# A change to a kernel

A Trainium2 kernel in Tile for eight cores. Each change is traced through the code before it is run; then its result is given, and at the end why.

## The inputs

From the reference program:

~~~python
kernel_name = 'mk_adaln_d1_jaxref_r8_f36996'
_drawn_inputs = setup_float32
def setup_float32(seed: int=0):
    np.random.seed(seed)
    _w = jnp.asarray
    def _L0_attn_setup():
        import jax, jax.numpy as jnp
        import numpy as np
        NH = 16
        key = jax.random.key(0)
        ks = jax.random.split(key, 5)
        B, T, D = (2, 256, 256)
        scale = 0.02
        return {'x': jax.random.normal(ks[0], (B, T, D), dtype=jnp.float32), 'Wq': jax.random.normal(ks[1], (D, D), dtype=jnp.float32) * scale, 'Wk': jax.random.normal(ks[2], (D, D), dtype=jnp.float32) * scale, 'Wv': jax.random.normal(ks[3], (D, D), dtype=jnp.float32) * scale, 'Wo': jax.random.normal(ks[4], (D, D), dtype=jnp.float32) * scale}
    _L0_attn_in = _L0_attn_setup()
    def _L0_ffn_setup():
        import jax, jax.numpy as jnp
        import numpy as np
        TOP_K = 2
        key = jax.random.key(0)
        ks = jax.random.split(key, 5)
        B, S, D, F, E = (2, 128, 256, 512, 8)
        scale_in = 1.0 / np.sqrt(D)
        scale_f = 1.0 / np.sqrt(F)
        return {'hidden_states': jax.random.normal(ks[0], (B, S, D), dtype=jnp.float32), 'gate_w': jax.random.normal(ks[1], (D, E), dtype=jnp.float32) * scale_in, 'w1': jax.random.normal(ks[2], (E, D, F), dtype=jnp.float32) * scale_in, 'w3': jax.random.normal(ks[3], (E, D, F), dtype=jnp.float32) * scale_in, 'w2': jax.random.normal(ks[4], (E, F, D), dtype=jnp.float32) * scale_f}
    _L0_ffn_in = _L0_ffn_setup()
    _L0_c = _w((lambda *s: np.random.randn(*s).astype(np.float32) * 0.05)(4, 256))
    _L0_wmod = _w((lambda *s: np.random.randn(*s).astype(np.float32) * 0.05)(256, 6 * 256) * 256 ** (-0.5))
    _d = {'L0_attn_x': _L0_attn_in['x'], 'L0_attn_Wq': _L0_attn_in['Wq'], 'L0_attn_Wk': _L0_attn_in['Wk'], 'L0_attn_Wv': _L0_attn_in['Wv'], 'L0_attn_Wo': _L0_attn_in['Wo'], 'L0_ffn_gate_w': _L0_ffn_in['gate_w'], 'L0_ffn_w1': _L0_ffn_in['w1'], 'L0_ffn_w3': _L0_ffn_in['w3'], 'L0_ffn_w2': _L0_ffn_in['w2'], 'L0_c': _L0_c, 'L0_wmod': _L0_wmod}
    _x0 = _d['L0_attn_x']
    _d['L0_attn_x'] = jax.random.normal(jax.random.fold_in(jax.random.key(0), 1), (4, 512, 256), dtype=_x0.dtype)
    del _x0
    return _d
def setup_float32(seed=0):
    import zlib
    import numpy as np
    out = dict(_drawn_inputs(seed))
    spreads = {}
    factors = {'L0_attn_Wq': 8.0, 'L0_attn_Wk': 8.0, 'L0_attn_Wv': 8.0, 'L0_attn_Wo': 8.0}
    for name, (base, spread) in spreads.items():
        noise = np.random.default_rng([zlib.crc32(name.encode()), seed]).standard_normal(out[name].shape)
        drawn = base * np.exp(spread * noise) if base else spread * noise
        out[name] = jnp.asarray(drawn.astype(out[name].dtype))
    for name, factor in factors.items():
        out[name] = (out[name] * factor).astype(out[name].dtype)
    return out
def setup_inputs():
    return {k: jnp.asarray(v).astype(jnp.bfloat16) for k, v in setup_float32(0).items()}
~~~

## The kernel

This version passes the check below.

~~~python
import numpy as np
import ml_dtypes
import concourse.bass as bass
from concourse import mybir
F32 = mybir.dt.float32
BF16 = mybir.dt.bfloat16
ACT = mybir.ActivationFunctionType
ALU = mybir.AluOpType
AX = mybir.AxisListType
NE = 8
def input_shard_spec():
    return {
        "L0_attn_x": (("core_a", "core_b"), None, None),
        "L0_c": (("core_a", "core_b"), None),
    }
def kernel(tc, ins, outs):
    nc = tc.nc
    x, c = ins["L0_attn_x"], ins["L0_c"]
    wq, wk, wv, wo = (ins["L0_attn_W" + n] for n in "qkvo")
    gw, w1, w3, w2 = (ins["L0_ffn_" + n] for n in ("gate_w", "w1", "w3", "w2"))
    wmod = ins["L0_wmod"]
    out = outs[0]
    p = np.arange(128)
    k32 = np.arange(32)
    cb = np.zeros((128, 456), np.float32)
    cb[:, 0:128] = np.eye(128)
    cb[:, 128:136] = np.arange(8)[None, :]
    cb[:, 136:264] = (p[:, None] < p[None, :])
    cb[:, 264:328] = np.arange(1, 65)[None, :]
    cbt = nc.inline_tensor(cb.astype(ml_dtypes.bfloat16), name="const_bf")
    ce = np.zeros((32, 11, 128), np.float32)
    for g in range(4):
        ce[:, g, :] = (p[None, :] == 32 * g + k32[:, None])
        ce[g, 4, :] = (p // 32 == g)
        ce[g, 5, :] = np.where(p >= 32 * (g + 1), -30000.0, 0.0)
    ce[:, 6, 0:32] = np.where(k32[None, :] > k32[:, None], -30000.0, 0.0)
    ce[:, 6, 32:64] = np.where(k32[None, :] < k32[:, None], -30000.0, 0.0)
    for par in range(2):
        ce[par, 7 + par, :] = -1.0
        ce[par, 9 + par, :] = -1.0
        for g in range(1, 4):
            ce[2 + g, 9 + par, :] = (p // 32 == g)
    cet = nc.inline_tensor(np.tile(ce.reshape(32, 11 * 128), (4, 1)).astype(ml_dtypes.bfloat16), name="const_mask")
    cf = np.zeros((2, 128, 6), np.float32)
    even = ((p // 16) % 2 == 0).astype(np.float32)
    for h in range(2):
        cf[h, :, 0] = 0.25 * even
        cf[h, :, 1] = 0.25 * (1 - even)
        cf[h, :, 2] = h
        cf[h, :, 3] = 1 - h
        cf[h, :, 4] = -30000.0 * (1 - h)
        cf[h, :, 5] = -30000.0 * h
    cft = nc.inline_tensor(cf.reshape(256, 6), name="const_f")
    h = nc.sync.snap(nc.sync.partition_id() % 2)
    ha = nc.scalar.snap(nc.scalar.partition_id() % 2)
    with (
        tc.sbuf_pool(name="sb", bufs=1) as sb,
        tc.sbuf_pool(name="wk", bufs=3) as wkp,
        tc.psum_pool(name="psA", bufs=6) as psA,
        tc.psum_pool(name="psB", bufs=2) as psB,
    ):
        def pa(dt=F32, n=512):
            return psA.tile([128, n], dt, name="pa", tag="a")
        def pb(shape, dt=F32):
            return psB.tile(shape, dt, name="pb", tag="b")
        dz = sb.tile([128, 512], BF16, name="dz")
        nc.vector.memset(dz[:], 0.0)
        def keep_warm(n, cols=512):
            t = pb([128, 512])
            for _ in range(n):
                nc.tensor.matmul(t[:, 0:cols], lhsT=dz[:, 0:128], rhs=dz[:, 0:cols], start=True, stop=True)
        xb = sb.tile([128, 4, 256], BF16, name="xb")
        cbs = sb.tile([128, 456], BF16, name="cbs")
        ces = sb.tile([128, 11, 128], BF16, name="ces")
        cfs = sb.tile([128, 6], F32, name="cfs")
        wn = sb.tile([128, 4, 2, 256], BF16, name="wn")
        cT = sb.tile([128, 2], BF16, name="cT")
        wm = sb.tile([128, 2, 1536], BF16, name="wm")
        gws = sb.tile([128, 2, 8], BF16, name="gws")
        xr = x[0]
        wmr = wmod.rearrange("(k p) n -> p k n", p=128)
        nc.gpsimd.dma_start(out=cbs[:], in_=cbt[:, :])
        nc.sync.dma_start(out=xb[:, 0, :], in_=xr[bass.ds(h * 128, 128), :])
        nc.scalar.dma_start(out=xb[:, 1, :], in_=xr[bass.ds((1 - ha) * 128, 128), :])
        nc.sync.dma_start(out=xb[:, 2, :], in_=xr[bass.ds((3 - h) * 128, 128), :])
        nc.scalar.dma_start(out=xb[:, 3, :], in_=xr[bass.ds((2 - 2 * ha) * 128, 128), :])
        nc.sync.dma_start(out=wn[:, 1], in_=wk.rearrange("(k p) i -> p k i", p=128))
        nc.scalar.dma_start(out=cT[:], in_=c[0, :].rearrange("(k p) -> p k", p=128))
        nc.sync.dma_start(out=wn[:, 0], in_=wq.rearrange("(k p) i -> p k i", p=128))
        nc.scalar.dma_start(out=wm[:, :, 0:512], in_=wmr[:, :, 0:512])
        nc.sync.dma_start(out=cfs[:], in_=cft[bass.ds(h * 128, 128), :])
        nc.sync.dma_start(out=wn[:, 2], in_=wv.rearrange("(k p) i -> p k i", p=128))
        nc.sync.dma_start(out=ces[:].rearrange("p a b -> p (a b)"), in_=cet[:, :])
        nc.gpsimd.dma_start(out=gws[:], in_=gw.rearrange("(k p) e -> p k e", p=128))
        nc.sync.dma_start(out=wm[:, :, 512:1536], in_=wmr[:, :, 512:1536])
        nc.sync.dma_start(out=wn[:, 3], in_=wo.rearrange("(k p) i -> p k i", p=128))
        w1s, w3s, w2s = [], [], []
        for e in range(NE):
            a = sb.tile([128, 2, 512], BF16, name=f"w1_{e}")
            b = sb.tile([128, 2, 512], BF16, name=f"w3_{e}")
            d = sb.tile([128, 4, 256], BF16, name=f"w2_{e}")
            nc.sync.dma_start(out=a[:], in_=w1[e].rearrange("(k p) f -> p k f", p=128))
            nc.sync.dma_start(out=b[:], in_=w3[e].rearrange("(k p) f -> p k f", p=128))
            nc.sync.dma_start(out=d[:], in_=w2[e].rearrange("(k p) f -> p k f", p=128))
            w1s.append(a); w3s.append(b); w2s.append(d)
        ident = cbs[:, 0:128]
        iota8 = cbs[:, 128:136]
        before = cbs[:, 136:264]
        iota64 = cbs[:, 264:328]
        order = tc.manual_schedule(engines={mybir.EngineType.PE, mybir.EngineType.DVE, mybir.EngineType.Activation, mybir.EngineType.Pool})
        order.__enter__()
        keep_warm(11)
        warm = sb.tile([128, 1], F32, name="warm")
        nc.gpsimd.memset(warm[:], 0.0)
        nc.scalar.activation(warm[:], warm[:], ACT.Tanh)
        th = sb.tile([128, 2], F32, name="th")
        sc = sb.tile([128, 2], BF16, name="sc")
        mod = sb.tile([128, 12], F32, name="mod")
        def mod_cols(js):
            modp = pb([128, 12])
            for j in js:
                for k in range(2):
                    nc.tensor.matmul(modp[:, j:j + 1], lhsT=wm[:, k, j * 128:(j + 1) * 128],
                                     rhs=sc[:, k:k + 1], start=(k == 0), stop=(k == 1))
            return modp
        wT = sb.tile([128, 4, 2, 256], BF16, name="wT")
        def wtrans_pe(w, src):
            t = pb([128, 2, 256], BF16)
            for k in range(2):
                for oc in range(2):
                    nc.tensor.transpose(t[:, k, oc * 128:(oc + 1) * 128],
                                        src[:, oc, k * 128:(k + 1) * 128], ident)
            return t
        def wtrans(w, src):
            nc.scalar.copy(wT[:, w], wtrans_pe(w, src)[:])
        Va = sb.tile([128, 4, 16, 17], BF16, name="Va")
        mt = sb.tile([128, 2, 2, 4, 32], BF16, name="mt")
        nc.gpsimd.memset(mt[:], 0.0)
        for g in range(1, 4):
            nc.gpsimd.memset(mt[0:32 * g, :, :, :, 2 + g], -30000.0)
        nc.gpsimd.memset(Va[:], 1.0)
        st = sb.tile([128, 4, 6], F32, name="st")
        mv = sb.tile([128, 4, 2], F32, name="mv")
        rs = sb.tile([128, 4], F32, name="rs")
        mhalf = sb.tile([128, 4], F32, name="mhalf")
        nc.gpsimd.memset(mhalf[:], -0.5)
        xn = sb.tile([128, 4, 256], BF16, name="xn")
        hT = sb.tile([128, 2, 512], BF16, name="hT")
        def rstd(dst, var, n):
            t = wkp.tile([128, n], F32, name="rt", tag=f"rt{n}")
            nc.vector.tensor_scalar(t[:], var, 1e-5, None, ALU.add)
            nc.gpsimd.tensor_tensor(dst, t[:], mhalf[:, 0:n], ALU.pow)
        def stats(i):
            nc.vector.bn_stats(st[:, i, :], xb[:, i, :])
            nc.vector.bn_aggr(mv[:, i, :], st[:, i, :])
        stats(0)
        stats(1)
        stats(2)
        stats(3)
        rstd(rs[:], mv[:, :, 1], 4)
        wtrans(1, wn[:, 1])
        nc.scalar.activation(th[:], cT[:], ACT.Tanh, scale=0.5)
        nc.vector.tensor_scalar(th[:], th[:], 0.5, 0.5, ALU.mult, ALU.add)
        nc.vector.tensor_tensor(sc[:], th[:], cT[:], ALU.mult)
        keep_warm(1)
        wtrans(0, wn[:, 0])
        keep_warm(1)
        modp = mod_cols(range(4))
        nmr = sb.tile([128, 4], F32, name="nmr")
        tps = [pa(BF16, 512) for _ in range(2)]
        nc.vector.scalar_tensor_tensor(nmr[:], mv[:, :, 0], -1.0, rs[:], ALU.mult, ALU.mult)
        nc.scalar.activation(xn[:, 1, :], xb[:, 1, :], ACT.Identity, scale=rs[:, 1:2], bias=nmr[:, 1:2])
        for i in (0, 2, 3):
            nc.vector.tensor_scalar(xn[:, i, :], xb[:, i, :], mv[:, i, 0:1], rs[:, i:i + 1], ALU.subtract, ALU.mult)
        nc.vector.tensor_copy(mod[:, 0:2], modp[:, 0:2])
        nc.vector.tensor_scalar(mod[:, 2:4], modp[:, 2:4], 1.0, None, ALU.add)
        keep_warm(1)
        for i in (0, 2, 1, 3):
            for k in range(2):
                nc.tensor.transpose(tps[k][:, i * 128:(i + 1) * 128], xn[:, i, k * 128:(k + 1) * 128], ident)
        wtrans_v = wtrans_pe(2, wn[:, 2])
        nc.vector.tensor_scalar(hT[:, 0, :], tps[0][:], mod[:, 2:3], mod[:, 0:1], ALU.mult, ALU.add)
        nc.scalar.activation(hT[:, 1, :], tps[1][:], ACT.Identity, scale=mod[:, 3:4], bias=mod[:, 1:2])
        hx = sb.tile([128, 2, 128], BF16, name="hx")
        def make_hx():
            nc.vector.tensor_scalar(hx[:], hT[:, :, 0:128], cfs[:, 2:3], None, ALU.mult)
            nc.vector.scalar_tensor_tensor(hx[:], hT[:, :, 256:384], cfs[:, 3:4], hx[:], ALU.mult, ALU.add)
        ih = sb.tile([128, 2, 128], BF16, name="ih")
        for i in range(2):
            nc.gpsimd.tensor_scalar(ih[:, i], ident, cfs[:, 2 + i:3 + i], None, ALU.mult)
        xc = sb.tile([128, 2, 256], BF16, name="xc")
        for i in range(2):
            nc.gpsimd.tensor_scalar(xc[:, i], xb[:, 2 * i, :], mv[:, 2 * i, 0:1], None, ALU.subtract)
        scb = sb.tile([128, 2, 128], BF16, name="scb")
        nc.gpsimd.tensor_copy(scb[:], sc[:].unsqueeze(2).to_broadcast([128, 2, 128]))
        KT = sb.tile([128, 2, 512], BF16, name="KT")
        Qm = sb.tile([128, 2, 2, 3, 128], BF16, name="Qm")
        Vx = sb.tile([128, 2, 272], BF16, name="Vx")
        mT = sb.tile([128, 2, 3, 128], BF16, name="mT")
        def qkproj(cc):
            kp = pa()
            qp = pa()[:, 0:256].rearrange("p (s t) -> p s t", s=2)
            for k in range(2):
                nc.tensor.matmul(qp, lhsT=wT[:, 0, k, cc * 128:(cc + 1) * 128],
                                 rhs=hT[:, k, :].rearrange("p (a b t) -> p a b t", a=2, b=2)[:, :, 0],
                                 start=(k == 0), stop=(k == 1))
            nc.vector.tensor_scalar(Qm[:, 0, cc, 0:2, :], qp, cfs[:, 0:1], None, ALU.mult)
            nc.vector.tensor_scalar(Qm[:, 1, cc, 0:2, :], qp, cfs[:, 1:2], None, ALU.mult)
            for k in range(2):
                nc.tensor.matmul(kp[:], lhsT=wT[:, 1, k, cc * 128:(cc + 1) * 128], rhs=hT[:, k, :],
                                 start=(k == 0), stop=(k == 1))
            nc.scalar.copy(KT[:, cc], kp[:])
        def qxproj():
            qx = pb([128, 2, 128])
            for cc in range(2):
                for k in range(2):
                    nc.tensor.matmul(qx[:, cc], lhsT=wT[:, 0, k, cc * 128:(cc + 1) * 128], rhs=hx[:, k, :],
                                     start=(k == 0), stop=(k == 1), skip_group_check=True)
            nc.vector.tensor_scalar(Qm[:, 0, :, 2, :], qx[:], cfs[:, 0:1], None, ALU.mult)
            nc.scalar.activation(Qm[:, 1, :, 2, :], qx[:], ACT.Copy, scale=cfs[:, 1:2])
        def vproj():
            for b2 in range(2):
                vp = pa().rearrange("p (b o) -> p b o", b=2)
                for i in range(2):
                    for k in range(2):
                        t0 = (2 * b2 + i) * 128
                        nc.tensor.matmul(vp[:, i, :], lhsT=hT[:, k, t0:t0 + 128], rhs=wT[:, 2, k, :],
                                         start=(k == 0), stop=(k == 1), skip_group_check=True)
                nc.scalar.copy(Va[:, 2 * b2:2 * b2 + 2, :, 0:16], vp.rearrange("p b (h d) -> p b h d", h=16))
        def vxs():
            for sl in range(2):
                nc.gpsimd.tensor_scalar(Vx[:, sl, :], Va[:, 3].rearrange("p h d -> p (h d)"),
                                        cfs[:, 2 + sl:3 + sl], None, ALU.mult)
        def clamp(dst, src, shape, nm):
            m = sb.tile(shape, F32, name=nm + "m")
            s = sb.tile(shape, F32, name=nm + "s")
            g = sb.tile(shape, F32, name=nm + "g")
            nc.gpsimd.tensor_scalar(m[:], src, 0.25, None, ALU.max)
            nc.gpsimd.tensor_scalar(s[:], src, -0.25, None, ALU.min)
            nc.gpsimd.tensor_scalar(g[:], src, 0.0, None, ALU.is_ge)
            nc.gpsimd.tensor_tensor(m[:], m[:], s[:], ALU.subtract)
            nc.gpsimd.tensor_tensor(m[:], m[:], g[:], ALU.mult)
            nc.gpsimd.tensor_tensor(dst, m[:], s[:], ALU.add)
        ga = sb.tile([128, 2], F32, name="ga")
        gb = sb.tile([128, 256], F32, name="gb")
        wog = sb.tile([128, 2, 256], BF16, name="wog")
        sbb = sb.tile([128, 2, 128], BF16, name="sbb")
        ones = sb.tile([128, 128], BF16, name="ones")
        gwc = sb.tile([128, 2, 8], BF16, name="gwc")
        gk = sb.tile([128, 2, 8], F32, name="gk")
        def gate_consts():
            t = pb([128, 2, 8])
            for k in range(2):
                nc.tensor.matmul(t[:, 0], lhsT=ones[:], rhs=gwc[:, k], start=(k == 0), stop=(k == 1), skip_group_check=True)
            for k in range(2):
                nc.tensor.matmul(t[:, 1], lhsT=sbb[:, k], rhs=gws[:, k], start=(k == 0), stop=(k == 1), skip_group_check=True)
            nc.scalar.copy(gk[:], t[:])
        gbraw = sb.tile([128, 256], F32, name="gbraw")
        def mod_rest():
            modp2 = pb([128, 512])
            for j in range(4, 10):
                for k in range(2):
                    nc.tensor.matmul(modp2[:, j:j + 1], lhsT=wm[:, k, j * 128:(j + 1) * 128],
                                     rhs=sc[:, k:k + 1], start=(k == 0), stop=(k == 1), skip_group_check=True)
            for k in range(2):
                nc.tensor.matmul(modp2[:, 256:512], lhsT=scb[:, k, :], rhs=wm[:, k, 1280:1536],
                                 start=(k == 0), stop=(k == 1), skip_group_check=True)
            mr = sb.tile([128, 6], F32, name="mr")
            nc.scalar.copy(mr[:], modp2[:, 4:10])
            nc.scalar.copy(gbraw[:], modp2[:, 256:512])
            nc.gpsimd.tensor_copy(mod[:, 6:8], mr[:, 2:4])
            nc.gpsimd.tensor_scalar(mod[:, 8:10], mr[:, 4:6], 1.0, None, ALU.add)
            nc.gpsimd.memset(ones[:], 1.0)
            nc.gpsimd.tensor_copy(sbb[:], mr[:, 2:4].unsqueeze(2).to_broadcast([128, 2, 128]))
            for k in range(2):
                nc.gpsimd.tensor_scalar(gwc[:, k], gws[:, k], mod[:, 8 + k:9 + k], None, ALU.mult)
            clamp(ga[:], mr[:, 0:2], [128, 2], "ga")
        def wog_make():
            for oc in range(2):
                nc.gpsimd.tensor_scalar(wog[:, oc, :], wn[:, 3, oc, :], ga[:, oc:oc + 1], None, ALU.mult)
        mpa = sb.tile([128, 2, 4, 2], F32, name="mpa")
        mpd = sb.tile([128, 2, 4, 2, 2], F32, name="mpd")
        mpx = sb.tile([128, 2, 4, 2], F32, name="mpx")
        def kblk(r0, cc, kb, n=1):
            return KT[r0:r0 + 32, cc, kb * 128:(kb + n) * 128]
        def mmt(r0, o, l, r, st, sp):
            return lambda: nc.tensor.matmul(o, lhsT=l, rhs=r, start=st, stop=sp, tile_position=(r0, 0),
                                            skip_group_check=True)
        def p1(kind, cc, rp):
            mm = []
            rgs = (2 * rp, 2 * rp + 1)
            bk = {rg: pa() for rg in rgs}
            def score(rg, par, c0, c1, slot, kb, st, sp):
                r0 = 32 * rg
                mm.append(mmt(r0, bk[rg][:, c0:c1], Qm[r0:r0 + 32, par, cc, slot, :],
                              KT[r0:r0 + 32, cc, kb * 128:kb * 128 + c1 - c0], st, sp))
            if kind == "a":
                for par in range(2):
                    for rg in rgs:
                        score(rg, par, par * 256, par * 256 + 256, 1, 0, par == 0, True)
            elif kind == "x":
                for par in range(2):
                    for rg in rgs:
                        score(rg, par, par * 128, par * 128 + 128, 2, 3, par == 0, True)
            else:
                for rg in rgs:
                    r0 = 32 * rg
                    mm.append(mmt(r0, bk[rg][:].rearrange("p (c t) -> p c t", c=4), ces[r0:r0 + 32, 4, :],
                                  ces[r0:r0 + 32, 5, :].unsqueeze(1).to_broadcast([32, 4, 128]), True, False))
                for g in range(4):
                    for rg in rgs:
                        r0 = 32 * rg
                        o = bk[rg][:].rearrange("p (c t) -> p c t", c=4)[:, :, 32 * g:32 * g + 32]
                        mm.append(mmt(r0, o, ces[r0:r0 + 32, g, :],
                                      ces[r0:r0 + 32, 6, 0:32].unsqueeze(1).to_broadcast([32, 4, 32]), False, False))
                for sl in range(2):
                    for par in range(2):
                        for rg in rgs:
                            c0 = (sl * 2 + par) * 128
                            score(rg, par, c0, c0 + 128, sl, 2 * sl, False, True)
            def fin():
                for rg in rgs:
                    if kind == "a":
                        d, n, q = mpa[:, cc, rg], 512, 2
                    elif kind == "x":
                        d, n, q = mpx[:, cc, rg], 256, 2
                    else:
                        d, n, q = mpd[:, cc, rg].rearrange("p a b -> p (a b)"), 512, 4
                    nc.vector.tensor_reduce(d, bk[rg][:, 0:n].rearrange("p (q s) -> p q s", q=q), AX.X, ALU.max)
            return mm, fin
        Ps = {}
        def p2(kind, cc, rp):
            mm = []
            rgs = (2 * rp, 2 * rp + 1)
            bk = {rg: pa() for rg in rgs}
            nb = 1 if kind == "x" else 2
            for b2 in range(nb):
                for rg in rgs:
                    r0 = 32 * rg
                    kb, sl = {"a": (b2, 1), "x": (3, 2), "d": (2 * b2, b2)}[kind]
                    mm.append(mmt(r0, bk[rg][:, b2 * 256:b2 * 256 + 256], KT[r0:r0 + 32, cc, kb * 128:kb * 128 + 128],
                                  Qm[r0:r0 + 32, :, cc, sl, :], b2 == 0, False))
            if kind == "d":
                for g in range(4):
                    for rg in rgs:
                        r0 = 32 * rg
                        o = bk[rg][:].rearrange("p (c t) -> p c t", c=4)[:, :, 32 * g:32 * g + 32]
                        mm.append(mmt(r0, o, ces[r0:r0 + 32, g, :],
                                      ces[r0:r0 + 32, 6, 32:64].unsqueeze(1).to_broadcast([32, 4, 32]), False, False))
            for par in range(2):
                for rg in rgs:
                    r0 = 32 * rg
                    o = bk[rg][:, 0:nb * 256].rearrange("p (a b t) -> p a b t", a=nb, b=2)[:, :, par]
                    if kind == "d":
                        l, r = ces[r0:r0 + 32, 9 + par, :], mT[r0:r0 + 32, cc, 0:2, :]
                    elif kind == "a":
                        l, r = ces[r0:r0 + 32, 7 + par, :], mT[r0:r0 + 32, cc, 1, :].unsqueeze(1).to_broadcast([32, 2, 128])
                    else:
                        l, r = ces[r0:r0 + 32, 7 + par, :], mT[r0:r0 + 32, cc, 2:3, :]
                    mm.append(mmt(r0, o, l, r, False, True))
            def fin():
                for rg in rgs:
                    P = wkp.tile([128, nb * 256], BF16, name="P" + kind, tag="P" + kind, bufs=8)
                    nc.scalar.activation(P[:], bk[rg][:, 0:nb * 256], ACT.Exp)
                    Ps[kind, cc, rg] = P
            return mm, fin
        def run(*units):
            n = max(len(u[0]) for u in units)
            for i in range(n):
                for u in units:
                    for m in u[0][i * len(u[0]) // n:(i + 1) * len(u[0]) // n]:
                        m()
            for u in units:
                u[1]()
        def combine(cc, rp):
            g = slice(2 * rp, 2 * rp + 2)
            mm = wkp.tile([128, 2, 2], F32, name="mm", tag="mm")
            nc.vector.tensor_tensor(mm[:], mpd[:, cc, g, 1, :], mpa[:, cc, g], ALU.max)
            nc.vector.scalar_tensor_tensor(mt[:, cc, 0, g, 0:2], mpx[:, cc, g], cfs[:, 4:5], mpd[:, cc, g, 0, :],
                                           ALU.add, ALU.max)
            nc.vector.scalar_tensor_tensor(mt[:, cc, 1, g, 0:2], mpx[:, cc, g], cfs[:, 5:6], mm[:], ALU.add, ALU.max)
        def mtrans(cc, rp):
            t = pb([128, 3, 128])
            p0 = 64 * rp
            m = [mt[:, cc, sl, 2 * rp:2 * rp + 2].rearrange("p g x -> p (g x)") for sl in range(2)]
            for o, l, r, st_ in ((0, 0, ident, True), (1, 1, ident, False), (2, 0, ih[:, 0], False), (2, 1, ih[:, 1], False)):
                nc.tensor.matmul(t[p0:p0 + 64, o], lhsT=m[l], rhs=r, start=st_, stop=True, skip_group_check=True,
                                 tile_position=(0, p0))
            nc.scalar.copy(mT[p0:p0 + 64, cc], t[p0:p0 + 64])
        Os = {}
        def pv(cc, rp):
            for kind, col, sl, V in (("a", 0, 1, Vf[0]), ("a", 1, 1, Vf[1]), ("d", 0, 0, Vf[0]), ("d", 1, 1, Vf[2]),
                                     ("x", 0, 0, Vx[:, 0, :]), ("x", 0, 1, Vx[:, 1, :])):
                for rg in (2 * rp, 2 * rp + 1):
                    for par in range(2):
                        hd = cc * 8 + rg * 2 + par
                        o = sl * 136 + (rg * 2 + par) * 17
                        n0 = (col * 2 + par) * 128
                        nc.tensor.matmul(Os[cc][:, o:o + 17], lhsT=Ps[kind, cc, rg][:, n0:n0 + 128],
                                         rhs=V[:, hd * 17:(hd + 1) * 17], start=False, stop=kind == "x",
                                         skip_group_check=True)
        def open_o(cc):
            Os[cc] = pb([128, 512])
            nc.tensor.matmul(Os[cc][:], lhsT=dz[:, 0:128], rhs=dz[:], start=True, stop=False, skip_group_check=True)
        def kw(cc, n):
            for _ in range(n):
                nc.tensor.matmul(Os[cc][:, 272:512], lhsT=dz[:, 0:128], rhs=dz[:, 0:240], start=False, stop=False,
                                 skip_group_check=True)
        def rw(cc, rp, n):
            tb = pb([128, 512])
            mm = []
            for _ in range(n):
                for j, o in enumerate((Os[cc][:, 272:512], tb[:, 0:240])):
                    r0 = 32 * (2 * (1 - rp) + j)
                    mm.append(mmt(r0, o, dz[r0:r0 + 32, 0:128], dz[r0:r0 + 32, 0:240], j == 1, j == 1))
            return mm, lambda: None
        zz = sb.tile([128, 2, 256], BF16, name="zz")
        def norm(cc):
            den = wkp.tile([128, 16], F32, name="den", tag="den")
            Ov = Os[cc][:, 0:272].rearrange("p (s h d) -> p s h d", s=2, h=8)
            dv = den[:].rearrange("p (s h) -> p s h", s=2)
            nc.vector.reciprocal(dv, Ov[:, :, :, 16])
            for sl in range(2):
                nc.vector.tensor_tensor(zz[:, sl, cc * 128:(cc + 1) * 128].rearrange("p (h d) -> p h d", h=8),
                                        Ov[:, sl, :, 0:16], dv[:, sl].unsqueeze(2).to_broadcast([128, 8, 16]), ALU.mult)
        Vf = [Va[:, i].rearrange("p h d -> p (h d)") for i in range(4)]
        x2 = sb.tile([128, 2, 256], F32, name="x2")
        mine = sb.tile([128, 2, 256], BF16, name="mine")
        def chain(s):
            def t8(nm, dt=F32, n=8, sh=None):
                return wkp.tile(sh or [128, n], dt, name=nm, tag=nm)
            zT = wkp.tile([128, 2, 128], BF16, name="zT", tag="zT")
            t = pb([128, 2, 128], BF16)
            for k in range(2):
                nc.tensor.transpose(t[:, k, :], zz[:, s, k * 128:(k + 1) * 128], ident)
            if s == 0:
                nc.vector.tensor_copy(zT[:], t[:])
            else:
                nc.scalar.copy(zT[:], t[:])
            yield
            A = pa(n=256)
            B = pa().rearrange("p (k t) -> p k t", k=4)[:, 0:2]
            nc.tensor.matmul(A[:], lhsT=ident, rhs=xb[:, 2 * s, :], start=True, stop=False)
            for k in range(2):
                nc.tensor.matmul(A[:], lhsT=zT[:, k, :], rhs=wT[:, 3, k, :], start=False, stop=(k == 1))
            for d in range(2):
                nc.tensor.matmul(B[:, d], lhsT=xc[:, s, d * 128:(d + 1) * 128], rhs=ident, start=(d == 0), stop=False,
                                 skip_group_check=True)
                for k in range(2):
                    nc.tensor.matmul(B[:, d], lhsT=wT[:, 3, k, d * 128:(d + 1) * 128], rhs=zT[:, k, :], start=False,
                                     stop=(k == 1), skip_group_check=True)
            st2, mv2, rs2, nmean, nmr2 = t8("st2", n=6), t8("mv2", n=2), t8("rs2", n=1), t8("nmean", n=1), t8("nmr2", n=1)
            xn2 = wkp.tile([128, 256], BF16, name="xn2", tag="xn2")
            BT = wkp.tile([128, 2, 128], BF16, name="BT", tag="BT")
            nc.vector.bn_stats(st2[:], A[:])
            nc.vector.bn_aggr(mv2[:], st2[:])
            rstd(rs2[:], mv2[:, 1:2], 1)
            nc.vector.tensor_tensor(nmean[:], mv[:, 2 * s, 0:1], mv2[:, 0:1], ALU.subtract)
            nc.scalar.copy(BT[:], B)
            nc.scalar.copy(x2[:, s, :], A[:])
            yield
            lp = pb([128, 8])
            for k in range(2):
                nc.tensor.matmul(lp[:], lhsT=BT[:, k, :], rhs=gwc[:, k, :], start=(k == 0), stop=(k == 1))
            yield
            l0, lg, m8, i8f, nm = t8("l0"), t8("lg"), t8("m8"), t8("i8f"), t8("nm", n=1)
            ex, dn, sm = t8("ex"), t8("dn"), t8("sm", n=1)
            i8 = t8("i8", mybir.dt.uint32)
            oh = t8("oh", BF16, sh=[128, 2, 8])
            sel, posm, cmb = t8("sel", BF16), t8("posm", BF16), t8("cmb", BF16)
            G = wkp.tile([128, 8, 64], BF16, name="G", tag="G", bufs=2)
            GW = wkp.tile([128, 8, 64], BF16, name="GW", tag="GW", bufs=2)
            nc.vector.scalar_tensor_tensor(l0[:], gk[:, 0], nmean[:], lp[:], ALU.mult, ALU.add)
            nc.vector.scalar_tensor_tensor(lg[:], l0[:], rs2[:], gk[:, 1], ALU.mult, ALU.add)
            nc.vector.scalar_tensor_tensor(nmr2[:], mv2[:, 0:1], -1.0, rs2[:], ALU.mult, ALU.mult)
            nc.scalar.activation(xn2[:], A[:], ACT.Identity, scale=rs2[:], bias=nmr2[:])
            nc.vector.max(m8[:], lg[:])
            nc.vector.max_index(i8[:], m8[:], lg[:])
            yield
            nc.vector.tensor_copy(i8f[:], i8[:])
            nc.vector.tensor_tensor(oh[:], iota8.unsqueeze(1).to_broadcast([128, 2, 8]),
                                    i8f[:, 0:2].unsqueeze(2).to_broadcast([128, 2, 8]), ALU.is_equal)
            yield
            pp = pb([128, 8])
            for j in range(2):
                nc.tensor.matmul(pp[:], lhsT=before, rhs=oh[:, j], start=(j == 0), stop=(j == 1))
            nc.vector.tensor_tensor(sel[:], oh[:, 0], oh[:, 1], ALU.add)
            nc.vector.scalar_tensor_tensor(posm[:], pp[:], 1.0, sel[:], ALU.add, ALU.mult)
            for hf in range(2):
                nc.vector.tensor_tensor(G[:, 4 * hf:4 * hf + 4], iota64.unsqueeze(1).to_broadcast([128, 4, 64]),
                                        posm[:, 4 * hf:4 * hf + 4].unsqueeze(2).to_broadcast([128, 4, 64]), ALU.is_equal)
            yield
            X = wkp.tile([128, 2, 512], BF16, name="X", tag="X", bufs=2)
            Gf = G[:].rearrange("p e c -> p (e c)")
            GWf = GW[:].rearrange("p e c -> p (e c)")
            GT = wkp.tile([128, 4, 128], BF16, name="GT", tag="GT", bufs=2)
            xg = [pa() for _ in range(2)]
            for hf in range(2):
                c0, c1 = hf * 256, hf * 256 + 256
                for k in range(2):
                    nc.tensor.matmul(xg[hf][:, k * 256:k * 256 + 256], lhsT=xn2[:, k * 128:(k + 1) * 128], rhs=Gf[:, c0:c1],
                                     start=True, stop=True, skip_group_check=True)
            yield
            for hf in range(2):
                c0, c1 = hf * 256, hf * 256 + 256
                nc.vector.tensor_scalar(X[:, 0, c0:c1], xg[hf][:, 0:256], mod[:, 8:9], mod[:, 6:7], ALU.mult, ALU.add)
                nc.scalar.activation(X[:, 1, c0:c1], xg[hf][:, 256:512], ACT.Identity, scale=mod[:, 9:10], bias=mod[:, 7:8])
            XG[s] = (X, GT)
            yield
            nc.vector.tensor_scalar(nm[:], m8[:, 0:1], -0.5, None, ALU.mult)
            nc.scalar.activation(ex[:], m8[:], ACT.Tanh, bias=nm[:], scale=0.5)
            yield
            nc.vector.tensor_scalar(dn[:], ex[:], -1.0, 1.0, ALU.mult, ALU.add)
            nc.vector.reciprocal(dn[:], dn[:])
            nc.vector.scalar_tensor_tensor(ex[:], ex[:], 1.0, dn[:], ALU.add, ALU.mult)
            nc.vector.tensor_reduce(sm[:], ex[:], AX.X, ALU.add)
            yield
            nc.vector.reciprocal(sm[:], sm[:])
            nc.vector.tensor_scalar(ex[:, 0:2], ex[:, 0:2], sm[:], None, ALU.mult)
            nc.vector.tensor_scalar(cmb[:], oh[:, 0], ex[:, 0:1], None, ALU.mult)
            nc.vector.scalar_tensor_tensor(cmb[:], oh[:, 1], ex[:, 1:2], cmb[:], ALU.mult, ALU.add)
            nc.gpsimd.tensor_tensor(GW[:], G[:], cmb[:].unsqueeze(2).to_broadcast([128, 8, 64]), ALU.mult)
            yield
            gt = pb([128, 4, 128], BF16)
            for pr in range(4):
                nc.tensor.transpose(gt[:, pr], GWf[:, pr * 128:(pr + 1) * 128], ident)
            nc.scalar.copy(GT[:], gt[:])
        XG = {}
        def ffn(s):
            X, GT = XG[s]
            hids = []
            ys = []
            def down(pr):
                yp = pa(n=256)
                for f in range(4):
                    for i in range(2):
                        nc.tensor.matmul(yp[64 * i:64 * i + 64, :], lhsT=hids[pr][:, i, f, :],
                                         rhs=w2s[2 * pr + i][:, f, :], start=(f == 0), stop=(f == 3),
                                         tile_position=(0, 64 * i), skip_group_check=True)
                y = wkp.tile([128, 256], BF16, name="y", tag="y", bufs=8)
                nc.scalar.copy(y[:], yp[:])
                ys.append(y)
            def up(e):
                pr, i = divmod(e, 2)
                if i == 0:
                    hids.append(wkp.tile([128, 2, 4, 64], BF16, name="hid", tag="hid", bufs=8))
                hid = hids[pr]
                gu = pa().rearrange("p (w f c) -> p w f c", w=2, f=4)
                for w, ws in ((0, w1s[e]), (1, w3s[e])):
                    for f in range(4):
                        for k in range(2):
                            nc.tensor.matmul(gu[:, w, f], lhsT=ws[:, k, f * 128:(f + 1) * 128],
                                             rhs=X[:, k, e * 64:(e + 1) * 64], start=(k == 0), stop=(k == 1),
                                             skip_group_check=True)
                sg = wkp.tile([128, 4, 64], BF16, name="sg", tag="sg", bufs=8)
                nc.scalar.activation(sg[:], gu[:, 0], ACT.Silu)
                nc.vector.tensor_tensor(hid[:, i], gu[:, 1], sg[:], ALU.mult)
            def scatter():
                acc = pb([128, 256])
                for pr in range(4):
                    nc.tensor.matmul(acc[:], lhsT=GT[:, pr], rhs=ys[pr][:], start=(pr == 0), stop=(pr == 3))
                ag = wkp.tile([128, 256], F32, name="ag", tag="ag")
                nc.vector.tensor_tensor(ag[:], acc[:], gb[:], ALU.mult)
                nc.vector.tensor_tensor(mine[:, s, :], ag[:], x2[:, s, :], ALU.add)
            return up, down, scatter
        qkproj(0)
        qkproj(1)
        mod_rest()
        make_hx()
        nc.scalar.copy(wT[:, 2], wtrans_v[:])
        qs = [(0, 0), (0, 1), (1, 0), (1, 1)]
        run(p1("a", *qs[0]))
        qxproj()
        run(p1("d", *qs[0]))
        vproj()
        vxs()
        wog_make()
        clamp(gb[:], gbraw[:], [128, 256], "gb")
        run(p1("x", *qs[0]))
        gate_consts()
        open_o(0)
        nxt = p1("a", *qs[1])
        run((nxt[0], lambda: None))
        for i in range(1, 4):
            q, pq = qs[i], qs[i - 1]
            combine(*pq)
            nxt[1]()
            kw(0, 6 if i == 1 else 1)
            mtrans(*pq)
            run(p1("d", *q), rw(0, q[1], 4))
            kw(0, 6 if i == 1 else 1)
            if i > 1:
                pv(*qs[i - 2])
            if i == 2:
                wtrans(3, wog[:])
            run(p1("x", *q), p2("a", *pq))
            run(p2("d", *pq), rw(0, pq[1], 4))
            if i < 3:
                nxt = p1("a", *qs[i + 1])
                run(p2("x", *pq), (nxt[0], lambda: None))
            else:
                run(p2("x", *pq))
        combine(*qs[3])
        norm(0)
        open_o(1)
        kw(1, 2)
        mtrans(*qs[3])
        kw(1, 2)
        pv(*qs[2])
        run(p2("a", *qs[3]))
        kw(1, 1)
        run(p2("d", *qs[3]))
        kw(1, 2)
        run(p2("x", *qs[3]))
        nc.scalar.activation(warm[:], warm[:], ACT.Silu)
        kw(1, 5)
        pv(*qs[3])
        norm(1)
        def store(s):
            every = sb.tile([128, 8, 256], BF16, name=f"every{s}")
            with tc.collective(replica_groups=[list(range(8))], shared_outs=[every[:]], sems=1) as cc:
                (recv,) = cc.sems
                cc.remote_dma_broadcast_einops(every[:], mine[:, s], remote_sem=recv, repeat="R p f -> S p R f")
                cc.wait_inc(recv, 16, acquire=[every[:]])
            ev = every[:].rearrange("p (b h) d -> p b h d", h=2)
            for hh in range(2):
                r0 = hh * 128 if s == 0 else (3 - hh) * 128
                nc.sync.dma_start(out=out[:, r0:r0 + 128, :].rearrange("b p d -> p b d"), in_=ev[:, :, hh, :])
        h0, h1 = chain(0), chain(1)
        keep_warm(2)
        next(h0)
        next(h1)
        keep_warm(1)
        next(h0)
        next(h0)
        next(h1)
        keep_warm(2)
        next(h0)
        next(h0)
        next(h1)
        keep_warm(3)
        next(h0)
        next(h1)
        keep_warm(3)
        next(h0)
        next(h0)
        keep_warm(2)
        next(h1)
        next(h0)
        up, down, scat = ffn(0)
        up(0)
        next(h1)
        up(1)
        next(h0)
        up(2)
        next(h0)
        up(3)
        down(0)
        up(4)
        next(h1)
        next(h1)
        up(5)
        down(1)
        next(h1)
        up(6)
        next(h1)
        up(7)
        next(h0, None)
        down(2)
        next(h1)
        up1, down1, scat1 = ffn(1)
        up1(0)
        up1(1)
        down(3)
        up1(2)
        up1(3)
        scat()
        store(0)
        down1(0)
        up1(4)
        next(h1, None)
        up1(5)
        down1(1)
        up1(6)
        up1(7)
        down1(2)
        keep_warm(1)
        down1(3)
        scat1()
        order.__exit__(None, None, None)
        store(1)
~~~

## The check

Each version is built for the chip and then run in the instruction-level simulator with its race detector on. The run must end, and the outputs must be finite and agree with the reference within bounds. A version can fail by a data race, a semaphore race, a deadlock, NaN or inf, wrong values, a read of memory that it has not written, or a refusal by the build. The simulator fills memory that was never written with NaN and refuses most reads of bytes that still belong to an earlier tile. Tile gives a tile its slot at its first write; tiles of one tag take their slots in the order in which the code first writes them, while other ready work may be reordered; a deadlock over slots is found when the kernel is built. The race detector takes semaphore waits and drains, with what follows from them, as order. Queue order serves between TensorE's matmuls and transposes, except in the row-tile case below; on another engine it does not order a compute instruction's write after an earlier compute instruction's read, whatever the distance. It also counts as data races, when nothing orders them, two engines on one PSUM bank and 32-partition quadrant, reads included; two matmuls from different row tiles of one tiling mode into one bank and quadrant; and two Pool instructions in which different Q7 cores both read or both write the same 16 partitions, the cores being counted from each operand's start partition. A wait on an engine's compute instruction covers its earlier compute instructions. Most reads of SBUF or PSUM bytes last written under another tensor's name are refused, padding included.

## Change 1, to the kernel above

~~~diff
--- before.py
+++ after.py
@@ -406,11 +406,13 @@
             for _ in range(n):
                 nc.tensor.matmul(Os[cc][:, 272:512], lhsT=dz[:, 0:128], rhs=dz[:, 0:240], start=False, stop=False,
                                  skip_group_check=True)
-        def rw(cc, rp, n):
-            tb = pb([128, 512])
+        def rw(cc, rp, n, both=True):
+            dst = [Os[cc][:, 272:512]]
+            if both:
+                dst.append(pb([128, 512])[:, 0:240])
             mm = []
             for _ in range(n):
-                for j, o in enumerate((Os[cc][:, 272:512], tb[:, 0:240])):
+                for j, o in enumerate(dst):
                     r0 = 32 * (2 * (1 - rp) + j)
                     mm.append(mmt(r0, o, dz[r0:r0 + 32, 0:128], dz[r0:r0 + 32, 0:240], j == 1, j == 1))
             return mm, lambda: None
@@ -585,16 +587,18 @@
             q, pq = qs[i], qs[i - 1]
             combine(*pq)
             nxt[1]()
-            kw(0, 6 if i == 1 else 1)
+            kw(0, 6 if i == 1 else 2)
             mtrans(*pq)
-            run(p1("d", *q), rw(0, q[1], 4))
-            kw(0, 6 if i == 1 else 1)
+            run(p1("d", *q), rw(0, q[1], 5, False))
+            if i == 1:
+                kw(0, 2)
+            run(p1("x", *q), p2("a", *pq))
+            run(p2("d", *pq), rw(0, pq[1], 5))
             if i > 1:
                 pv(*qs[i - 2])
             if i == 2:
                 wtrans(3, wog[:])
-            run(p1("x", *q), p2("a", *pq))
-            run(p2("d", *pq), rw(0, pq[1], 4))
+            kw(0, 4 if i == 1 else 1)
             if i < 3:
                 nxt = p1("a", *qs[i + 1])
                 run(p2("x", *pq), (nxt[0], lambda: None))
~~~

### Trace

1. The diff, in order.
 - `rw(cc, rp, n, both=True)`: `dst` always holds `Os[cc][:, 272:512]`. The `pb` tile (tag "b", 2 slots) is taken only when `both` is true. The loop walks `dst`, so `both=False` gives one matmul per trip.
 - `kw(0, 6 if i == 1 else 2)` before `mtrans`: filler count only.
 - `rw(0, q[1], 5, False)` beside `p1("d")`: Os bank only, no `tb`.
 - The old `kw(0, 6 or 1)` after it becomes `kw(0, 2)` for i == 1 and nothing for i = 2, 3.
 - `run(p1("x"), p2("a"))` and `run(p2("d"), rw(0, pq[1], 5))` move ahead of `pv` and `wtrans(3, ...)`.
 - `kw(0, 4 or 1)` is added after these.

2. Values and bits. All filler multiplies `dz`, memset to zero, so products are 0. In `rw` the flags are `j == 1`, so the Os write (j = 0) has start False and never clears the bank's bits. With `both=False` only j = 0 exists. `open_o` opened the whole bank with start=True over 512 columns. The running sums in columns 0:272 are untouched. Values hold.

3. The moved `pv(*qs[i - 2])`. It reads `Ps["a"|"d"|"x", ...]` of unit i-2. At i = 2 that is unit 0, whose `p2("x")` ran at i = 1. Each kind has tag "P"+kind with bufs=8, and four units times two rg make 8 tiles, so no slot is reused. At i = 3, `pv` takes unit 1, and `norm(0)` comes after the loop. `qs[2]` and `qs[3]` are cc = 1 and follow `open_o(1)`. Each unit is still accumulated once before its norm.

4. Could tag "b" deadlock? One slot holds Os[0]. The other serves the `mtrans` t (released by the `mT` copy), then the second rw's `tb` (PE writes only), then at i = 2 the tile of `wtrans_pe` (released by the ACT copy), then the next `mtrans`. No tile waits on a later one. Closed.

5. Could tag "a" deadlock? Order of first writes: a, d, then A (`p2 a`) and x interleaved, D, then X and next a interleaved. Six slots make three pairs: D takes d's. The reduces of a and d are issued before A and D, and the reduce of x in the run before D. Order of this tag is unchanged. Closed.

6. Row tiles on the Os bank. `r0 = 32 * (2 * (1 - rp) + j)`. Each is a K = 32 matmul with 128 output columns, hence all four quadrants.
 - i = 1: q = (0,1), first rw at row 0; pq = (0,0), second rw at row 64.
 - i = 2: q = (1,0), first rw at row 64; pq = (0,1), second at row 0.
 - i = 3: q = (1,1), first at row 0; pq = (1,0), second at row 64.
 Each trip therefore writes one bank from two different row tiles of the same tiling mode. The Trainium skill's PSUM page says that different row tiles cannot access one bank at the same time and that software must synchronize them; error 1004 or wrong sums were measured. The question is what stands between the two.

7. Before the change, `kw(0, 6 or 1)` stood there: K = 128 matmuls into the Os bank that use all row groups, and for i > 1 `pv` as well. Such a matmul shares rows with both tiles and separates them in queue order. At i = 1 the new code keeps `kw(0, 2)`. Closed for i = 1.

8. At i = 2 the instructions between the two rw sets are `p1("x")` and `p2("a")`, then the first part of `p2("d")`. All go through `mmt` with 32-row slices and tile positions (r0, 0). None is a full-array matmul, and none changes the mode. `pv` and `wtrans` now come later.

9. Might a semaphore wait close it? Interleaving of the first set: `p1("d")` has 2 + 8 + 8 = 18 matmuls, rw has 5. Slice at trip 17: 17*5//18 = 4 to 5, so rw element 4 is issued after the p1 matmul of index 17, the last one. The earlier rw elements come before it.
 The DVE reduces of d wait on p1 matmuls 16 and 17. A wait on an instruction covers its earlier ones, so these reduces cover rw elements 0 to 3 but not element 4.
 Second set: `p2("d")` has 4 + 8 + 4 = 16 matmuls, rw has 10. At trip 1, 2*10//16 = 1, so its element 0 writes Os after p2d matmul 1. Those p2d matmuls take d's slots and wait on the d reduces, which gives order for elements 0 to 3 only.

10. Other waits of PE in that stretch: `p1("x")` and `p2("a")` take between them the slots of the previous X and of a, the former released by Exp, which followed PE work before the first rw. a's slots are released by `nxt[1]()`, also earlier. `mT` comes from the ACT copy in `mtrans`, before the first rw. `tb` in the second rw takes the slot of `mtrans`'s t, released by that same copy. With `both=False` there is no first `tb`. The reduces of x and the Exps of A may wait on later PE work, but no PE instruction waits on them before the second rw's Os write.

11. Might row order carry it? Element 4 (row 64 at i = 2) is followed on row 64 by `p2("a")` of unit 1? Unit 1 has rp = 1, so its row groups are 2 and 3, rows 64 and 96: yes, the same tile. That orders element 4 before `p2("a")` on row 64 only. The second rw starts on row 0, and nothing waited on links row 64 to row 0 after element 4. The Trainium skill's TensorE page says that MATMULs complete in issue order, yet the PSUM page still reports collisions between row tiles, and the stated check gives no queue order across them. The same holds at i = 3, row 0 against row 64.

12. Is the data dependency tracked so that a wait is added? Both are TensorE writes to one tile, so they receive queue order only. Nothing printed adds a semaphore.

13. Weighing: values, bits, tag order and the moved `pv` hold. The removed full-array `kw` for i = 2 and 3 left the last matmul of the first filler set and the second set's Os writes in one bank and quadrants from different row tiles with no order. This depends on fixed issue order, not on a chance schedule, so the forecast is a PSUM bank conflict reported as a data race.

Verdict before the run: it fails with a data race (chance of passing: 17 in 100).

### Result

The version failed with a data race.

~~~text
concourse.bass_interp.WorkerRaceCondition: Worker process crashed during simulation: 1 (exit code 1), 2 (exit code 1), 3 (exit code 1), 4 (exit code 1), 5 (exit code 1), 6 (exit code 1), 7 (exit code 1), 8 (exit code 1)
Worker 1 raised bass_rust.PsumBankConflict: PSUM bank conflict (core 0): PE WRITE(pb_441) and the earlier PE WRITE(pb_441) both use PSUM bank 7, partitions 0-31, and nothing orders them: the earlier instruction is PE instruction #288 and engine PE is only synchronized with PE instructions through #286. PSUM collision: two Tensor Engine matmuls from different row tiles (stationary operands at SBUF partitions 0 and 64, tiling mode 32x128) write the same PSUM bank quadrant (partitions 0-127 and 0-127) without ordering. The PE array runs different row tiles of one tiling mode concurrently; on trn2 [cut]
Prior Instruction I-491 :  PE Matmult out=[dt.float32@pb_441_set+272:[[512, 128], [1, 240]]] in=[dt.bfloat16@dz_110_set:[[512, 32], [1, 240]], dt.bfloat16@dz_110_set:[[512, 32], [1, 128]]] start_tensor_calc=False stop_tensor_calc=False tile_size=(32, 128) tile_position=(0, 0) ldweights=False  layer=timed_kernel
Current Instruction I-523 :  PE Matmult out=[dt.float32@pb_441_set+272:[[512, 128], [1, 240]]] in=[dt.bfloat16@dz_110_set+32768:[[512, 32], [1, 240]], dt.bfloat16@dz_110_set+32768:[[512, 32], [1, 128]]] start_tensor_calc=False stop_tensor_calc=False tile_size=(32, 128) tile_position=(64, 0) ldweights=False  layer=timed_kernel
Prior Instruction Traceback:
File "kernel.py", line 592, in kernel
run(p1("d", *q), rw(0, q[1], 5, False))
File "kernel.py", line 372, in run
m()
File "kernel.py", line 287, in <lambda>
return lambda: nc.tensor.matmul(o, lhsT=l, rhs=r, start=st, stop=sp, tile_position=(r0, 0),
Current Instruction Tracebac
~~~

## Trying a fix

Tile `pb_441` is `Os[0]`. Prior I-491 (row 0) and current I-523 (row 64) fit i = 1: `q[1]` is 1, `pq[1]` is 0. Recounting `PE` from the start makes the last filler of `rw(0, q[1], 5, False)` matmul 144; at two instructions each, #288, likely a weight load and a matmul. #286 is then `p1("d")`'s last. That is step 9's arithmetic, but step 7 wrongly closed i = 1: the full-array `kw(0, 2)` supplies no wait. The change set this off: four trips with two targets left the last Os filler ahead of the end of `p1("d")`. A repair must put the last filler before that matmul, whose reduce `p2("d")` awaits. Swapping the units of that `run` does so at i = 1, 2 and 3, keeping all five fillers.

~~~diff
--- before.py
+++ after.py
@@ -590,5 +590,5 @@
             kw(0, 6 if i == 1 else 2)
             mtrans(*pq)
-            run(p1("d", *q), rw(0, q[1], 5, False))
+            run(rw(0, q[1], 5, False), p1("d", *q))
             if i == 1:
                 kw(0, 2)
~~~

At trip 17 the fifth filler now precedes `p1("d")` matmul 17. The second row group's reduce covers it, and `p2("d")` matmul 1 waits for that reduce before the next Os filler. Tile counts and tag order stay the same. Each second set and the next first set use the same row tile. The remaining risk is that at i = 2 or 3 D takes slots other than d's, or that the moved `pv` hides another conflict; both seem small. Chance of passing: 88 in 100.

The patched version passed the check.

The pass confirms that issuing the last filler before the final `p1("d")` matmul leaves nothing for the check to report; the patched version was not run on a chip. It does not show that i = 2 and 3 would have failed alone. The patch cures the fault by letting an existing reduce cover every first-set filler. All five stay; what goes is only each filler's place behind its trip's `p1("d")` matmul. The "must" of the try is too strong: a wait that covers the last filler itself, or one row tile for all the fillers on that bank, would answer the rule too.

## Why change 1 failed

The deciding rule is in the stated check and the PSUM page: row tiles of one mode need synchronisation on one bank and quadrant. Before the change the last Os filler, the seventh of eight, came in trip 15, so the d reduces covered it. Harm on a chip is unclear: the page measured a collision for concurrent row tiles, yet the TensorE page says matmuls complete in program order, and full-array matmuls lie between.

The trace in hindsight. The deciding count is step 9: the reduces cover fillers 0 to 3, not filler 4.

The trace placed it in the wrong trips, through a wrong account of `kw`. Step 7, "Closed for i = 1", is false, since the reported pair had `kw(0, 2)` between its writes. Its "separates them in queue order" is false for this check too. The "removed full-array `kw`" of step 13 is therefore not the cause.

The i = 2 and i = 3 pairs have the same uncovered filler, but the failing run stopped before them. The patched version changes the unit order in all three trips.

To carry over. When row-tiled matmuls change number, target or place, find the last one on each shared bank and quadrant and check that a wait covers it before another row tile of the same tiling mode writes there; in this check full-array matmuls between the two did not serve as that order.
